# A change to a kernel

A Trainium2 kernel in Tile for eight cores. Each change is traced through the code before it is run; then its result is given, and at the end why.

## The inputs

From the reference program:

~~~python
kernel_name = 'mk_prb_d1_jaxref_r4_54702a'
~~~

The reference program's inputs, by name, type and shape, before any split over the cores:

~~~text
L0_attn_x: bfloat16 [2, 1024, 512]
L0_attn_wq: bfloat16 [512, 512]
L0_attn_bq: bfloat16 [512]
L0_attn_wk: bfloat16 [512, 512]
L0_attn_bk: bfloat16 [512]
L0_attn_wv: bfloat16 [512, 512]
L0_attn_bv: bfloat16 [512]
L0_attn_wo: bfloat16 [512, 512]
L0_attn_bo: bfloat16 [512]
L0_ffn_W_router: bfloat16 [512, 8]
L0_ffn_W_gate: bfloat16 [512, 1376]
L0_ffn_W_up: bfloat16 [512, 1376]
L0_ffn_W_down: bfloat16 [1376, 512]
L0_ffn_sA_gate: bfloat16 [512, 8]
L0_ffn_sB_gate: bfloat16 [8, 1376]
L0_ffn_sA_up: bfloat16 [512, 8]
L0_ffn_sB_up: bfloat16 [8, 1376]
L0_ffn_sA_down: bfloat16 [1376, 8]
L0_ffn_sB_down: bfloat16 [8, 512]
L0_ffn_A_gate: bfloat16 [8, 512, 8]
L0_ffn_B_gate: bfloat16 [8, 8, 1376]
L0_ffn_A_up: bfloat16 [8, 512, 8]
L0_ffn_B_up: bfloat16 [8, 8, 1376]
L0_ffn_A_down: bfloat16 [8, 1376, 8]
L0_ffn_B_down: bfloat16 [8, 8, 512]
L0_ffn_expert_bias: bfloat16 [8]
~~~

## The kernel

This version passes the check below.

~~~python
import concourse.bass as bass
import concourse.tile as tile
from concourse import mybir
from concourse.masks import make_identity
from concourse.libnrt import (
    PhysicalAddress,
    get_dma_mask_from_physical,
    logical_to_physical_core_id,
)
BF = mybir.dt.bfloat16
F32 = mybir.dt.float32
ALU = mybir.AluOpType
ACTF = mybir.ActivationFunctionType
AX = mybir.AxisListType
D = 512
H = 16
DFF = 1376
FM = 1280
FT = DFF - FM
BLK = [(0, 256, 2), (256, 512, 4), (768, 608, 4)]
TILES = [(b, slice(j, 128 * n, n), 128) for b, (_, _, n) in enumerate(BLK) for j in range(n)] + [(2, slice(512, 608), FT)]
NT = len(TILES)
OFF = [0, 2, 6]
PAIRS = [(0, 1), (2, 3), (4, 5), (6, 7), (8, 9), (10,)]
T = 2
E8 = 8
def input_shard_spec():
    sq = (("core_a", "core_b"), "hbm")
    return {
        "L0_attn_x": ("core_a", ("core_b", "hbm"), None),
        "L0_attn_wq": sq,
        "L0_attn_wk": sq,
        "L0_attn_wv": sq,
        "L0_attn_wo": sq,
    }
def kernel(tc, ins, outs):
    nc = tc.nc
    a = lambda n: ins["L0_attn_" + n]
    f = lambda n: ins["L0_ffn_" + n]
    out = outs[0]
    groups = [list(range(8))]
    with (
        tc.tile_pool(name="w", bufs=1) as wp,
        tc.tile_pool(name="s", bufs=1) as sp,
        tc.tile_pool(name="tmp", bufs=2) as tp,
        tc.tile_pool(name="ps", bufs=1, space=bass.MemoryType.PSUM) as pp,
    ):
        def bank(shape, dtype, tag, bufs):
            return pp.tile(shape, dtype, tag=tag, name=tag, bufs=bufs)
        def cols(k):
            return slice(256 * (k // 2) + k % 2, 256 * (k // 2) + 256, 2)
        with tc.manual_schedule():
            body(nc, tc, wp, sp, tp, bank, cols, a, f, out, groups)
def body(nc, tc, wp, sp, tp, bank, cols, a, f, out, groups):
    ones = sp.tile([128, 256], BF, name="ones")
    nc.vector.memset(ones[:], 1.0)
    ident = sp.tile([128, 128], BF, name="ident")
    make_identity(nc, ident[:])
    eps = sp.tile([128, 1], F32, name="eps")
    nc.vector.memset(eps[:], 1e-5)
    expo = sp.tile([128, 1], F32, name="expo")
    sd = sp.tile([128, T], F32, name="sd")
    mask = sp.tile([128, 128], BF, name="mask")
    nc.vector.memset(mask[:], 0.0)
    for q in range(4):
        nc.vector.memset(mask[32 * q : 32 * q + 32, 32 * q : 32 * q + 32], 1.0)
    wsel = sp.tile([128, T, 9], F32, name="wsel")
    nc.vector.memset(wsel[:, :, 0:1], 0.125)
    lans = sp.tile([128, T, 4, 32], BF, name="lans")
    nc.vector.memset(lans[:], 0.0)
    pid = nc.vector.partition_id()
    va_sb = sp.tile([128, T, 4, 130], BF, name="va_sb")
    nc.vector.memset(va_sb[:, :, :, 128:130], 1.0)
    x_sb = sp.tile([128, T, D], BF, name="x_sb")
    x_v = a("x")[:, :, :].rearrange("b (p t) d -> p (b t) d", t=T)
    nc.sync.dma_start(out=x_sb[:, 0, :], in_=x_v[:, 0, :])
    ws_sb = wp.tile([128, 4, 256], BF, name="ws_sb")
    def load_ws(i, eng=nc.sync):
        eng.dma_start(out=ws_sb[:, i, :], in_=a(("wk", "wv", "wq", "wo")[i])[:, :])
    load_ws(0, nc.scalar)
    nc.scalar.activation(expo[:], eps[:], ACTF.Sqrt)
    A_raw = wp.tile([128, 18, 4, 8], BF, name="A_raw")
    def load_a(i, nm):
        for h in range(2):
            nc.sync.dma_start(
                out=A_raw[:, 8 * i : 8 * i + 8, 2 * h : 2 * h + 2, :].rearrange("p e k r -> p e (k r)"),
                in_=f("A_" + nm)[:, 256 * h : 256 * h + 256, :].rearrange("e (p k) r -> p e (k r)", k=2),
            )
        nc.sync.dma_start(
            out=A_raw[:, 16 + i, :, :].rearrange("p (h k) r -> p h (k r)", h=2),
            in_=f("sA_" + nm)[:, :].rearrange("(h p k) r -> p h (k r)", h=2, k=2),
        )
    W_sb = {}
    for nm in ("gate", "up"):
        W_sb[nm] = [wp.tile([128, 4, c], BF, name=f"W_{nm}{b}") for b, (_, c, _) in enumerate(BLK)]
    def load_w(b, nm, eng):
        base, c, _ = BLK[b]
        for h in range(2):
            eng.dma_start(
                out=W_sb[nm][b][:, 2 * h : 2 * h + 2, :],
                in_=f("W_" + nm)[256 * h : 256 * h + 256, base : base + c].rearrange("(p k) f -> p k f", k=2),
            )
    Bx = wp.tile([128, DFF], BF, name="Bx")
    Bs = wp.tile([128, DFF], BF, name="Bs")
    nc.sync.dma_start(out=x_sb[:, 1, :], in_=x_v[:, 1, :])
    load_ws(1)
    load_ws(2)
    bk_row = wp.tile([1, D], BF, name="bk_row")
    nc.sync.dma_start(out=bk_row[:], in_=a("bk")[:].rearrange("(o c) -> o c", o=1))
    load_w(0, "up", nc.gpsimd)
    load_w(0, "gate", nc.sync)
    eb_sb = wp.tile([128, E8], BF, name="eb_sb")
    wall = [wp.tile([128, 8, 256], BF, name=f"wall{i}") for i in range(4)]
    first = tc.collective(replica_groups=groups, shared_outs=[w[:] for w in wall[0:3]], sems=3)
    cc = first.__enter__()
    wr_sb = wp.tile([128, 4, E8], BF, name="wr_sb")
    nc.gpsimd.dma_start(
        out=wr_sb[:].rearrange("p (h k) e -> p h (k e)", h=2),
        in_=f("W_router")[:, :].rearrange("(h p k) e -> p h (k e)", h=2, k=2),
    )
    cc.wait_entry_barrier(synchronizes=[w[:] for w in wall[0:3]])
    load_ws(3)
    nc.sync.dma_start(out=eb_sb[:], in_=f("expert_bias")[:].rearrange("(o c) -> o c", o=1).to_broadcast([128, E8]))
    warm = bank([128, 256], F32, "g", 2)
    def keep_warm(n):
        for i in range(n):
            nc.tensor.matmul(warm[:], lhsT=ones[:, 0:128], rhs=ones[:], start=True, stop=True)
    keep_warm(10)
    st = sp.tile([128, T, 6], F32, name="st")
    mv = sp.tile([128, T, 2], F32, name="mv")
    rstd = sp.tile([128, T], F32, name="rstd")
    nrstd = sp.tile([128, T], F32, name="nrstd")
    nmean = sp.tile([128, T], F32, name="nmean")
    xn = sp.tile([128, T, D], BF, name="xn")
    xT = sp.tile([128, 4, T, 128], BF, name="xT")
    xnT = sp.tile([128, 4, T, 128], BF, name="xnT")
    def transpose_x(src, t, tag):
        ps = bank([128, 4, 128], BF, tag, 2)
        for k in range(4):
            nc.tensor.transpose(ps[:, k, :], src[:, t, cols(k)], ident[:])
        return ps
    wsT = [wp.tile([128, 2, 128], BF, name=f"wsT{i}") for i in range(4)]
    def transpose_ws(i):
        ps = bank([128, 2, 128], BF, "tr", 2)
        for kk in range(2):
            nc.tensor.transpose(ps[:, kk, :], ws_sb[:, i, kk::2], ident[:])
        return ps
    def share(cc, i, sem):
        return cc.remote_dma_broadcast_einops(
            wall[i][:], wsT[i][:].rearrange("p k c -> p (k c)"), remote_sem=sem, repeat="R p c -> S p R c"
        )
    wv4 = [w[:].rearrange("p (j h) (k c) -> p j h k c", h=2, k=2) for w in wall]
    def sq_rhs(i, k):
        return wv4[i][:, :, k // 2, k % 2, :]
    def sq_lhsT(i, k, j):
        return wv4[i][:, j, k // 2, k % 2, :]
    def xn_of(t):
        nc.vector.reciprocal(rstd[:, t : t + 1], sd[:, t : t + 1])
        nc.vector.tensor_scalar(
            xn[:, t, :], x_sb[:, t, :], mv[:, t, 0:1], rstd[:, t : t + 1], ALU.subtract, ALU.mult
        )
    def gu_bank(nm, tag=None):
        return bank([128, 2, 256], F32, tag or ("g" if nm == "gate" else "u"), 2)
    def gu_mm(nm, i, ps, s_, first):
        for jx, j in enumerate(PAIRS[i]):
            b, cs_, rows = TILES[j]
            for k in range(4):
                nc.tensor.matmul(
                    ps[0:rows, jx, s_],
                    lhsT=W_sb[nm][b][:, k, cs_],
                    rhs=xnT[:, k, :, :].rearrange("p t c -> p (t c)")[:, s_],
                    start=(first and jx == 0 and k == 0),
                    stop=False,
                )
    def gu_main(nm, i, tag=None):
        ps = gu_bank(nm, tag)
        gu_mm(nm, i, ps, slice(0, 256), True)
        return ps
    H0, H1 = slice(0, 128), slice(128, 256)
    wps = transpose_ws(0)
    nc.scalar.copy(wsT[0][:], wps[:])
    nc.vector.bn_stats(st[:, 0, :], x_sb[:, 0, :])
    nc.vector.bn_aggr(mv[:, 0, :], st[:, 0, :])
    nc.scalar.activation(sd[:, 0:1], mv[:, 0, 1:2], ACTF.Sqrt, bias=eps[:])
    nc.vector.bn_stats(st[:, 1, :], x_sb[:, 1, :])
    xn_of(0)
    nc.vector.bn_aggr(mv[:, 1, :], st[:, 1, :])
    xps = [transpose_x(x_sb, 0, "misc")]
    keep_warm(2)
    wps = transpose_ws(1)
    nc.scalar.copy(wsT[1][:], wps[:])
    xps.append(transpose_x(x_sb, 1, "misc"))
    nc.scalar.activation(sd[:, 1:2], mv[:, 1, 1:2], ACTF.Sqrt, bias=eps[:])
    xn_of(1)
    ps = transpose_x(xn, 0, "u")
    nc.scalar.copy(xnT[:, :, 0, :], ps[:])
    wps = transpose_ws(2)
    nc.scalar.copy(wsT[2][:], wps[:])
    kps = []
    for t in range(T):
        kp = bank([128, D], F32, "g" if t == 0 else "tr", 2)
        kps.append(kp)
        if t == 0:
            nc.tensor.matmul(kp[:], lhsT=ones[0:1, 0:128], rhs=bk_row[:], start=True, stop=False)
            ps = transpose_x(xn, 1, "tr")
            nc.vector.tensor_copy(xnT[:, :, 1, :], ps[:])
    nc.tensor.matmul(kps[1][:], lhsT=ones[0:1, 0:128], rhs=bk_row[:], start=True, stop=False)
    G, U = {}, {}
    U[0] = gu_bank("up")
    gu_mm("up", 0, U[0], H0, True)
    nc.scalar.copy(xT[:, :, 0, :], xps[0][:])
    nc.vector.tensor_copy(xT[:, :, 1, :], xps[1][:])
    nc.scalar.activation(expo[:], eps[:], ACTF.Exp)
    G[0] = gu_bank("gate")
    gu_mm("gate", 0, G[0], H0, True)
    gu_mm("up", 0, U[0], H1, False)
    rl = bank([128, 3, E8], F32, "misc", 2)
    for k in range(4):
        nc.tensor.matmul(rl[:, 2, :], lhsT=ones[:, 0:128], rhs=wr_sb[:, k, :], start=(k == 0), stop=(k == 3))
    for t in range(T):
        for k in range(4):
            nc.tensor.matmul(rl[:, t, :], lhsT=xT[:, k, t, :], rhs=wr_sb[:, k, :], start=(k == 0), stop=(k == 3))
    gu_mm("gate", 0, G[0], H1, False)
    incs = [share(cc, i, cc.sems[i]) for i in range(2)]
    bq_sb = wp.tile([128, 4], BF, name="bq_sb")
    with nc.allow_non_contiguous_dma(reason="bias column"):
        nc.gpsimd.dma_start(out=bq_sb[:], in_=a("bq")[:].rearrange("(j p) -> p j", p=128))
    incs.append(share(cc, 2, cc.sems[2]))
    nc.gpsimd.memset(A_raw[0:1, 0, 0, 0:1], 0.0)
    load_a(0, "gate")
    load_a(1, "up")
    for i in range(3):
        cc.wait_inc(cc.sems[i], incs[i], acquire=[wall[i][:]])
    first.__exit__(None, None, None)
    load_w(1, "gate", nc.sync)
    load_w(1, "up", nc.sync)
    for i, nm in enumerate(("gate", "up")):
        nc.sync.dma_start(out=Bx[64 * i : 64 * i + 64, :], in_=f("B_" + nm)[:, :, :].rearrange("e r f -> (e r) f"))
        for q in range(2):
            r0 = 64 * i + 32 * q
            nc.sync.dma_start(out=Bs[r0 : r0 + 8, :], in_=f("sB_" + nm)[:, :])
    load_w(2, "gate", nc.sync)
    load_w(2, "up", nc.sync)
    bv_c = wp.tile([128, 4, 32], BF, name="bv_c")
    for q in range(4):
        src = a("bv")[:].rearrange("(o j q e) -> o q j e", o=1, q=4, e=32)[:, q, :, :]
        nc.sync.dma_start(out=bv_c[32 * q : 32 * q + 32, :, :], in_=src.to_broadcast([32, 4, 32]))
    nc.vector.tensor_scalar(nmean[:], mv[:, :, 0], -1.0, None, ALU.mult)
    nc.vector.tensor_scalar(nrstd[:], rstd[:], -1.0, None, ALU.mult)
    cs = sp.tile([128, E8], F32, name="cs")
    nc.vector.tensor_copy(cs[:], rl[:, 2, :])
    lg = sp.tile([128, T, E8], F32, name="lg")
    ex = sp.tile([128, T, E8], F32, name="ex")
    for t in range(T):
        nc.vector.scalar_tensor_tensor(lg[:, t, :], cs[:], nmean[:, t : t + 1], rl[:, t, :], ALU.mult, ALU.add)
    for t in range(T):
        nc.vector.tensor_scalar(lg[:, t, :], lg[:, t, :], nrstd[:, t : t + 1], 80.0, ALU.mult, ALU.min)
    nc.scalar.activation(ex[:], lg[:], ACTF.Exp)
    sc = sp.tile([128, T, E8], F32, name="sc")
    nc.vector.tensor_scalar(ex[:], ex[:], 1.0, None, ALU.add)
    nc.vector.reciprocal(sc[:], ex[:])
    bi = sp.tile([128, T, E8], F32, name="bi")
    nc.vector.tensor_tensor(bi[:], sc[:], eb_sb[:].unsqueeze(1).to_broadcast([128, T, E8]), ALU.add)
    m8 = sp.tile([128, T, 8], F32, name="m8")
    rp = sp.tile([128, T, 8], F32, name="rp")
    for t in range(T):
        nc.vector.max(m8[:, t, :], bi[:, t, :])
    nc.vector.memset(m8[:, :, 2:8], -3.0e38)
    for t in range(T):
        nc.vector.match_replace(rp[:, t, :], m8[:, t, :], bi[:, t, :], 3.0e38)
    wps = transpose_ws(3)
    nc.scalar.copy(wsT[3][:], wps[:])
    kk_sb = sp.tile([128, T, D], BF, name="kk_sb")
    for t in range(T):
        kp = kps[t]
        for k in range(4):
            nc.tensor.matmul(kp[:], lhsT=xnT[:, k, t, :], rhs=sq_rhs(0, k), start=False, stop=(k == 3))
        r = tp.tile([128, D], F32, name="kr")
        e = tp.tile([128, D], F32, name="ke")
        nc.scalar.activation(r[:], kp[:], ACTF.Relu, scale=-1.0)
        nc.scalar.activation(e[:], r[:], ACTF.Exp, scale=-1.0)
        nc.vector.scalar_tensor_tensor(kk_sb[:, t, :], kp[:], 1.0, e[:], ALU.add, ALU.max)
        if t == 0:
            sel = sp.tile([128, T, E8], F32, name="sel")
            nc.vector.tensor_tensor(sel[:], rp[:], bi[:], ALU.not_equal)
            nc.vector.tensor_tensor(sel[:], sel[:], sc[:], ALU.mult)
            sm = sp.tile([128, T], F32, name="sm")
            nc.vector.tensor_reduce(sm[:], sel[:], AX.X, ALU.add)
            nc.vector.tensor_scalar(sm[:], sm[:], 1e-8, 8.0, ALU.add, ALU.mult)
            rs = sp.tile([128, T], F32, name="rs")
            nc.vector.reciprocal(rs[:], sm[:])
            nc.vector.tensor_tensor(
                wsel[:, :, 1:9], sel[:], rs[:].unsqueeze(2).to_broadcast([128, T, E8]), ALU.mult
            )
    for t in range(T):
        vp = bank([128, 4, 128], F32, "u" if t == 0 else "misc", 2)
        for k in range(4):
            nc.tensor.matmul(vp[:], lhsT=xnT[:, k, t, :], rhs=sq_rhs(1, k), start=(k == 0), stop=(k == 3))
        nc.scalar.copy(va_sb[:, t, :, 0:128], vp[:])
    bqn = sp.tile([128, 4], F32, name="bqn")
    bqp = sp.tile([128, 4], F32, name="bqp")
    nc.vector.tensor_scalar(bqn[:], bq_sb[:], -1.0, None, ALU.mult)
    nc.vector.tensor_scalar(bqp[:], bq_sb[:], 1.0, None, ALU.add)
    qT = sp.tile([128, 4, T * 128], BF, name="qT")
    def q_mm(jj):
        qp = bank([128, 2, 256], F32, ("tr", "misc")[jj], 2)
        for j in range(2):
            jb = jj * 2 + j
            for k in range(4):
                nc.tensor.matmul(
                    qp[:, j, :], lhsT=sq_lhsT(2, k, jb), rhs=xnT[:, k, :, :], start=(k == 0), stop=(k == 3)
                )
        return qp
    def q_elu(jj, qp):
        r = tp.tile([128, 2, 256], F32, name="kr")
        e = tp.tile([128, 2, 256], F32, name="ke")
        for j in range(2):
            nc.scalar.activation(r[:, j, :], qp[:, j, :], ACTF.Relu, scale=-1.0, bias=bqn[:, 2 * jj + j : 2 * jj + j + 1])
        nc.scalar.activation(e[:], r[:], ACTF.Exp, scale=-1.0)
        for j in range(2):
            jb = jj * 2 + j
            nc.vector.scalar_tensor_tensor(
                qT[:, jb, :], qp[:, j, :], bqp[:, jb : jb + 1], e[:, j, :], ALU.add, ALU.max
            )
    kv_my = sp.tile([128, 4, 33], BF, name="kv_my")
    kv_all = sp.tile([128, 8, 4 * 33], BF, name="kv_all")
    DB = BLK + [(FM, FT, 1)]
    wd_sb = [wp.tile([min(128, c), n, D], BF, name=f"wd{b}") for b, (_, c, n) in enumerate(DB)]
    q0 = q_mm(0)
    for jj in range(2):
        kvp = bank([128, 2, 130], F32, "misc", 2)
        for j in range(2):
            jb = jj * 2 + j
            for t in range(T):
                nc.tensor.matmul(
                    kvp[:, j, :],
                    lhsT=kk_sb[:, t, jb * 128 : jb * 128 + 128],
                    rhs=va_sb[:, t, jb, :],
                    start=(t == 0),
                    stop=(t == T - 1),
                )
        copy = nc.vector.tensor_copy if jj == 0 else nc.scalar.copy
        for q in range(4):
            s = slice(32 * q, 32 * q + 32)
            copy(kv_my[s, 2 * jj : 2 * jj + 2, 0:32], kvp[s, :, 32 * q : 32 * q + 32])
        copy(kv_my[:, 2 * jj : 2 * jj + 2, 32:33], kvp[:, :, 128:129])
    lap = bank([128, T, 144], F32, "tr", 2)
    for t in range(T):
        for k in range(4):
            nc.tensor.matmul(
                lap[:, t, :], lhsT=xnT[:, k, t, :], rhs=A_raw[:, :, k, :], start=(t == 0 and k == 0), stop=(t == 1 and k == 3)
            )
    lan = sp.tile([128, T, 128], BF, name="lan")
    for t in range(T):
        nc.vector.tensor_tensor(
            lan[:, t, :].rearrange("p (g e r) -> p g e r", g=2, e=8),
            lap[:, t, 0:128].rearrange("p (g e r) -> p g e r", g=2, e=8),
            wsel[:, t, 1:9].unsqueeze(1).unsqueeze(3).to_broadcast([128, 2, 8, 8]),
            ALU.mult,
        )
        nc.vector.tensor_scalar(
            lans[:, t, :, 0:8].rearrange("p (g a) r -> p g a r", g=2),
            lap[:, t, 128:144].rearrange("p (g r) -> p g r", g=2).unsqueeze(2).to_broadcast([128, 2, 2, 8]),
            0.125,
            None,
            ALU.mult,
        )
    q1 = q_mm(1)
    q_elu(0, q0)
    G[1] = gu_main("gate", 1)
    lat = bank([128, 2, T, 128], BF, "tr", 2)
    for t in range(T):
        nc.tensor.transpose(lat[:, 0, t, :], lan[:, t, :], ident[:])
        nc.tensor.transpose(lat[:, 1, t, :], lans[:, t, :, :].rearrange("p g r -> p (g r)"), ident[:])
    la = sp.tile([128, 2, 256], BF, name="la")
    nc.vector.tensor_copy(la[:].rearrange("p i c -> p (i c)"), lat[:].rearrange("p i t c -> p (i t c)"))
    q_elu(1, q1)
    U[1] = gu_main("up", 1)
    hT = [sp.tile([128, 2, 256], BF, name=f"hT{i}") for i in range(len(PAIRS))]
    def bcols(t, j):
        b, cs_, _ = TILES[j]
        return t[:, slice(BLK[b][0] + cs_.start, BLK[b][0] + cs_.stop, cs_.step)]
    def lora(ia, ib, s_=slice(0, 256)):
        for i in (ia, ib):
            for jx, j in enumerate(PAIRS[i]):
                rows = TILES[j][2]
                for ps, r0 in ((G[i], 0), (U[i], 64)):
                    nc.tensor.matmul(
                        ps[0:rows, jx, s_],
                        lhsT=bcols(Bx, j)[r0 : r0 + 64, :],
                        rhs=la[r0 : r0 + 64, 0, s_],
                        start=False,
                        stop=False,
                    )
        for jx in range(2):
            for q, i in enumerate((ia, ib)):
                if jx < len(PAIRS[i]):
                    j = PAIRS[i][jx]
                    rows = TILES[j][2]
                    for ps, r0 in ((G[i], 32 * q), (U[i], 64 + 32 * q)):
                        nc.tensor.matmul(
                            ps[0:rows, jx, s_],
                            lhsT=bcols(Bs, j)[r0 : r0 + 8, :],
                            rhs=la[r0 : r0 + 8, 1, s_],
                            start=False,
                            stop=(jx == len(PAIRS[i]) - 1),
                        )
    def act(ia, ib, s_=slice(0, 256)):
        for i in (ia, ib):
            n, rows = len(PAIRS[i]), TILES[PAIRS[i][0]][2]
            sg = tp.tile([128, 2, 256], F32, name="sg")
            nc.scalar.activation(sg[0:rows, 0:n, s_], G[i][0:rows, 0:n, s_], ACTF.Silu)
            nc.vector.tensor_tensor(hT[i][0:rows, 0:n, s_], sg[0:rows, 0:n, s_], U[i][0:rows, 0:n, s_], ALU.mult)
    lora(0, 1)
    act(0, 1)
    with tc.collective(replica_groups=groups, shared_outs=[wall[3][:], kv_all[:]], sems=2) as cc:
        inckv = cc.remote_dma_broadcast_einops(
            kv_all[:], kv_my[:].rearrange("p j e -> p (j e)"), remote_sem=cc.sems[0], repeat="R p c -> S p R c"
        )
        cc.wait_inc(cc.sems[0], inckv, acquire=[kv_all[:]])
        inco = share(cc, 3, cc.sems[1])
        for b in (1, 2, 3):
            nc.gpsimd.memset(wd_sb[b][0:1, 0, 0:1], 0.0)
        cc.wait_inc(cc.sems[1], inco, acquire=[wall[3][:]])
    for b, (base, c, n) in enumerate(DB):
        p = min(128, c)
        rows = slice(base, base + p * n)
        nc.sync.dma_start(out=wd_sb[b][:], in_=f("W_down")[rows, :].rearrange("(p j) d -> p j d", j=n))
    Ad_sb = []
    Bd_sb = wp.tile([72, D], BF, name="Bd_sb")
    with nc.allow_non_contiguous_dma(reason="narrow factors"):
        for b, (base, c, n) in enumerate(DB):
            p = min(128, c)
            rows = slice(base, base + p * n)
            t = wp.tile([p, 9, n, 8], BF, name=f"Ad{b}")
            nc.sync.dma_start(out=t[:, 0, :, :], in_=f("sA_down")[rows, :].rearrange("(p j) r -> p j r", j=n))
            nc.sync.dma_start(out=t[:, 1:9, :, :], in_=f("A_down")[:, rows, :].rearrange("e (p j) r -> p e j r", j=n))
            Ad_sb.append(t)
    nc.sync.dma_start(out=Bd_sb[0:8, :], in_=f("sB_down")[:, :])
    nc.sync.dma_start(out=Bd_sb[8:72, :], in_=f("B_down")[:, :, :].rearrange("e r d -> (e r) d"))
    bo_b = wp.tile([128, D], BF, name="bo_b")
    nc.sync.dma_start(out=bo_b[:], in_=a("bo")[:].rearrange("(o c) -> o c", o=1).to_broadcast([128, D]))
    kvs = sp.tile([128, 4, 33], F32, name="kvs")
    base = (pid // 4) * 4
    nc.vector.tensor_reduce(
        kvs[:], kv_all[:, bass.ds(base, 4), :].rearrange("p r (j e) -> p j e r", j=4), AX.X, ALU.add
    )
    kvk = sp.tile([128, 4, 132], BF, name="kvk")
    kvf = sp.tile([128, 4, 32], F32, name="kvf")
    nc.vector.tensor_tensor(kvf[:], bv_c[:], kvs[:, :, 32:33].to_broadcast([128, 4, 32]), ALU.mult)
    nc.vector.tensor_tensor(kvf[:], kvf[:], kvs[:, :, 0:32], ALU.add)
    nc.vector.tensor_tensor(
        kvk[:, :, 0:128].rearrange("p j (q e) -> p j q e", q=4),
        kvf[:].unsqueeze(2).to_broadcast([128, 4, 4, 32]),
        mask[:].rearrange("p (q e) -> p q e", q=4).unsqueeze(1).to_broadcast([128, 4, 4, 32]),
        ALU.mult,
    )
    nc.vector.tensor_tensor(
        kvk[:, :, 128:132],
        mask[:, 0:128:32].unsqueeze(1).to_broadcast([128, 4, 4]),
        kvs[:, :, 32:33].to_broadcast([128, 4, 4]),
        ALU.mult,
    )
    xb = sp.tile([128, T, D], F32, name="xb")
    for t in range(T):
        nc.gpsimd.tensor_tensor(xb[:, t, :], x_sb[:, t, :], bo_b[:], ALU.add)
    G[2] = gu_main("gate", 2, "misc")
    U[2] = gu_main("up", 2, "misc")
    G[3] = gu_main("gate", 3)
    U[3] = gu_main("up", 3)
    oT = sp.tile([128, 4, 256], BF, name="oT")
    o_sb = sp.tile([128, T, 4, 4, 32], BF, name="o_sb")
    den = bank([128, T, 4, 4], F32, "g", 2)
    num = [bank([128, 4, 128], F32, "tr", 2) for t in range(T)]
    for t in range(T):
        for j in range(4):
            q_ = qT[:, j, 128 * t : 128 * t + 128]
            nc.tensor.matmul(den[:, t, j, :], lhsT=q_, rhs=kvk[:, j, 128:132], start=True, stop=True)
            nc.tensor.matmul(num[t][:, j, :], lhsT=q_, rhs=kvk[:, j, 0:128], start=True, stop=True)
    rd = sp.tile([128, T, 4, 4], F32, name="rd")
    nc.vector.tensor_scalar(rd[:], den[:], 1e-8, None, ALU.add)
    nc.vector.reciprocal(rd[:], rd[:])
    def o_mul(t):
        nc.vector.tensor_tensor(
            o_sb[:, t, :, :, :],
            num[t][:].rearrange("p j (q e) -> p j q e", q=4),
            rd[:, t, :, :].unsqueeze(3).to_broadcast([128, 4, 4, 32]),
            ALU.mult,
        )
    o_mul(0)
    lora(2, 3)
    act(2, 3)
    o_mul(1)
    CH = [(0, 0, 512), (1, 0, 256), (1, 256, 256)]
    GR = [(1, 4), (4, 8)]
    mine = [sp.tile([128, n], BF, name=f"mine{c}") for c, (_, _, n) in enumerate(CH)]
    every = [sp.tile([128, 8, n], BF, name=f"every{c}") for c, (_, _, n) in enumerate(CH)]
    h2n = sp.tile([128, T, 72], BF, name="h2n")
    h2 = sp.tile([72, 256], BF, name="h2")
    def h_of(j, t):
        return hT[j // 2][0 : TILES[j][2], j % 2, 128 * t : 128 * t + 128]
    def out_attn(c, op):
        t, c0, n = CH[c]
        for k in range(4):
            r = sq_rhs(3, k)[:, c0 // 128 : (c0 + n) // 128, :]
            nc.tensor.matmul(op[:], lhsT=oT[:, k, 128 * t : 128 * t + 128], rhs=r, start=False, stop=False)
    def out_ffn(c, op, j0, j1):
        t, c0, n = CH[c]
        for j in range(j0, j1):
            b, _, rows = TILES[j]
            w = wd_sb[3][:, 0, c0 : c0 + n] if rows == FT else wd_sb[b][:, j - OFF[b], c0 : c0 + n]
            nc.tensor.matmul(op[:], lhsT=h_of(j, t), rhs=w, start=(j == 0), stop=False)
    def lora_down(t):
        h2p = bank([128, 72], F32, "misc", 2)
        for j, (b, _, rows) in enumerate(TILES):
            w = Ad_sb[3][:, :, 0, :] if rows == FT else Ad_sb[b][:, :, j - OFF[b], :]
            nc.tensor.matmul(h2p[:], lhsT=h_of(j, t), rhs=w, start=(j == 0), stop=(j == NT - 1))
        nc.vector.tensor_tensor(
            h2n[:, t, :].rearrange("p (e r) -> p e r", e=9),
            h2p[:].rearrange("p (e r) -> p e r", e=9),
            wsel[:, t, :].unsqueeze(2).to_broadcast([128, 9, 8]),
            ALU.mult,
        )
    def turn_h2(t):
        ps = bank([72, 128], BF, "misc", 2)
        nc.tensor.transpose(ps[:], h2n[:, t, :], ident[:])
        nc.scalar.copy(h2[:, 128 * t : 128 * t + 128], ps[:])
    def finish(c, op):
        t, c0, n = CH[c]
        nc.tensor.matmul(op[:], lhsT=h2[:, 128 * t : 128 * t + 128], rhs=Bd_sb[:, c0 : c0 + n], start=False, stop=True)
        nc.vector.tensor_tensor(mine[c][:], op[:], xb[:, t, c0 : c0 + n], ALU.add)
    def out_bank(c):
        return bank([128, CH[c][2]], F32, "tr", 2)
    def turn_o(t):
        ps = bank([128, 4, 128], BF, "g", 2)
        o_f = o_sb[:, t, :, :, :].rearrange("p j q e -> p (j q e)")
        for k in range(4):
            nc.tensor.transpose(ps[:, k, :], o_f[:, cols(k)], ident[:])
        nc.scalar.copy(oT[:, :, 128 * t : 128 * t + 128], ps[:])
    def last_gu(nm, i, t):
        (G if nm == "gate" else U)[i] = ps = gu_bank(nm, "misc" if i == 5 else None)
        gu_mm(nm, i, ps, (H0, H1)[t], True)
    last_gu("gate", 4, 0)
    last_gu("up", 4, 0)
    op = out_bank(0)
    out_ffn(0, op, 0, 2)
    last_gu("gate", 5, 0)
    last_gu("up", 5, 0)
    lora(4, 5, H0)
    act(4, 5, H0)
    turn_o(0)
    out_ffn(0, op, 2, 8)
    out_attn(0, op)
    lora_down(0)
    out_ffn(0, op, 8, NT)
    turn_h2(0)
    last_gu("gate", 4, 1)
    finish(0, op)
    last_gu("up", 4, 1)
    last_gu("gate", 5, 1)
    last_gu("up", 5, 1)
    lora(4, 5, H1)
    act(4, 5, H1)
    turn_o(1)
    op1 = out_bank(1)
    out_ffn(1, op1, 0, 8)
    out_attn(1, op1)
    lora_down(1)
    out_ffn(1, op1, 8, NT)
    turn_h2(1)
    op2 = out_bank(2)
    out_ffn(2, op2, 0, 4)
    finish(1, op1)
    out_ffn(2, op2, 4, NT)
    out_attn(2, op2)
    finish(2, op2)
    out_v = out[:, :, :].flatten_outer_dims().rearrange("(r p t) d -> t p r d", r=8, t=T)
    with tc.collective(replica_groups=groups, shared_outs=[e[:] for e in every], sems=len(CH) * len(GR)) as cc:
        for arm in tc.SwitchCoreId([mybir.EngineType.Pool, mybir.EngineType.SP], n=128):
            rank = arm.logical % 8
            root = arm.logical - rank
            if rank == 0:
                cc.wait_entry_barrier(synchronizes=[e[:] for e in every])
                for c, (t, c0, n) in enumerate(CH):
                    nc.sync.dma_start(out=out_v[t][:, 0, c0 : c0 + n], in_=mine[c][:])
                    for g, (r0, r1) in enumerate(GR):
                        inc = 0
                        for r in range(r0, r1):
                            src = logical_to_physical_core_id(root + r, arm.node_id_4)
                            inc += get_dma_mask_from_physical(src, int(arm) % 128).bit_count()
                        cc.wait_inc(cc.sems[2 * c + g], inc, acquire=[every[c][:, r0:r1, :]])
                        nc.sync.dma_start(out=out_v[t][:, r0:r1, c0 : c0 + n], in_=every[c][:, r0:r1, :])
            else:
                dst = logical_to_physical_core_id(root, arm.node_id_4)
                pa = PhysicalAddress.from_phys(dst)
                m = get_dma_mask_from_physical(int(arm) % 128, dst)
                for c in range(len(CH)):
                    cc.remote_dma(
                        every[c][:, rank, :],
                        mine[c][:],
                        remote_sem=cc.sems[2 * c + (rank >= GR[1][0])],
                        pid=pa.pnc,
                        routing_id=pa.rid,
                        dma_engine_mask=m,
                    )
~~~

## The check

Each version is built for the chip and then run in the instruction-level simulator with its race detector on. The run must end, and the outputs must be finite and agree with the reference within bounds. A version can fail by a data race, a semaphore race, a deadlock, NaN or inf, wrong values, a read of memory that it has not written, or a refusal by the build. The simulator fills memory that was never written with NaN and refuses most reads of bytes that still belong to an earlier tile. Tile gives a tile its slot at its first write; tiles of one tag take their slots in the order in which the code first writes them, while other ready work may be reordered; a deadlock over slots is found when the kernel is built. The race detector takes semaphore waits and drains, with what follows from them, as order. Queue order serves between TensorE's matmuls and transposes, except in the row-tile case below; on another engine it does not order a compute instruction's write after an earlier compute instruction's read, whatever the distance. It also counts as data races, when nothing orders them, two engines on one PSUM bank and 32-partition quadrant, reads included; two matmuls from different row tiles of one tiling mode into one bank and quadrant; and two Pool instructions in which different Q7 cores both read or both write the same 16 partitions, the cores being counted from each operand's start partition. A wait on an engine's compute instruction covers its earlier compute instructions. Most reads of SBUF or PSUM bytes last written under another tensor's name are refused, padding included.

## Change 1, to the kernel above

~~~diff
--- before.py
+++ after.py
@@ -66,8 +66,6 @@
         nc.vector.memset(mask[32 * q : 32 * q + 32, 32 * q : 32 * q + 32], 1.0)
     wsel = sp.tile([128, T, 9], F32, name="wsel")
     nc.vector.memset(wsel[:, :, 0:1], 0.125)
-    lans = sp.tile([128, T, 4, 32], BF, name="lans")
-    nc.vector.memset(lans[:], 0.0)
     pid = nc.vector.partition_id()
     va_sb = sp.tile([128, T, 4, 130], BF, name="va_sb")
     nc.vector.memset(va_sb[:, :, :, 128:130], 1.0)
@@ -79,15 +77,15 @@
         eng.dma_start(out=ws_sb[:, i, :], in_=a(("wk", "wv", "wq", "wo")[i])[:, :])
     load_ws(0, nc.scalar)
     nc.scalar.activation(expo[:], eps[:], ACTF.Sqrt)
-    A_raw = wp.tile([128, 18, 4, 8], BF, name="A_raw")
+    A_raw = wp.tile([128, 2, 9, 4, 8], BF, name="A_raw")
     def load_a(i, nm):
         for h in range(2):
             nc.sync.dma_start(
-                out=A_raw[:, 8 * i : 8 * i + 8, 2 * h : 2 * h + 2, :].rearrange("p e k r -> p e (k r)"),
+                out=A_raw[:, i, 1:9, 2 * h : 2 * h + 2, :].rearrange("p e k r -> p e (k r)"),
                 in_=f("A_" + nm)[:, 256 * h : 256 * h + 256, :].rearrange("e (p k) r -> p e (k r)", k=2),
             )
         nc.sync.dma_start(
-            out=A_raw[:, 16 + i, :, :].rearrange("p (h k) r -> p h (k r)", h=2),
+            out=A_raw[:, i, 0, :, :].rearrange("p (h k) r -> p h (k r)", h=2),
             in_=f("sA_" + nm)[:, :].rearrange("(h p k) r -> p h (k r)", h=2, k=2),
         )
     W_sb = {}
@@ -100,9 +98,7 @@
                 out=W_sb[nm][b][:, 2 * h : 2 * h + 2, :],
                 in_=f("W_" + nm)[256 * h : 256 * h + 256, base : base + c].rearrange("(p k) f -> p k f", k=2),
             )
-    Bx = wp.tile([128, DFF], BF, name="Bx")
-    Bs = wp.tile([128, DFF], BF, name="Bs")
-    nc.sync.dma_start(out=x_sb[:, 1, :], in_=x_v[:, 1, :])
+    B_sb = {nm: wp.tile([72, DFF], BF, name="B_" + nm) for nm in ("gate", "up")}
     load_ws(1)
     load_ws(2)
     bk_row = wp.tile([1, D], BF, name="bk_row")
@@ -193,7 +189,8 @@
     nc.scalar.activation(sd[:, 1:2], mv[:, 1, 1:2], ACTF.Sqrt, bias=eps[:])
     xn_of(1)
     ps = transpose_x(xn, 0, "u")
-    nc.scalar.copy(xnT[:, :, 0, :], ps[:])
+    for h in range(2):
+        nc.scalar.copy(xnT[:, 2 * h : 2 * h + 2, 0, :], ps[:, 2 * h : 2 * h + 2, :])
     wps = transpose_ws(2)
     nc.scalar.copy(wsT[2][:], wps[:])
     kps = []
@@ -204,10 +201,10 @@
             nc.tensor.matmul(kp[:], lhsT=ones[0:1, 0:128], rhs=bk_row[:], start=True, stop=False)
             ps = transpose_x(xn, 1, "tr")
             nc.vector.tensor_copy(xnT[:, :, 1, :], ps[:])
-    nc.tensor.matmul(kps[1][:], lhsT=ones[0:1, 0:128], rhs=bk_row[:], start=True, stop=False)
     G, U = {}, {}
     U[0] = gu_bank("up")
     gu_mm("up", 0, U[0], H0, True)
+    nc.tensor.matmul(kps[1][:], lhsT=ones[0:1, 0:128], rhs=bk_row[:], start=True, stop=False)
     nc.scalar.copy(xT[:, :, 0, :], xps[0][:])
     nc.vector.tensor_copy(xT[:, :, 1, :], xps[1][:])
     nc.scalar.activation(expo[:], eps[:], ACTF.Exp)
@@ -226,7 +223,7 @@
     with nc.allow_non_contiguous_dma(reason="bias column"):
         nc.gpsimd.dma_start(out=bq_sb[:], in_=a("bq")[:].rearrange("(j p) -> p j", p=128))
     incs.append(share(cc, 2, cc.sems[2]))
-    nc.gpsimd.memset(A_raw[0:1, 0, 0, 0:1], 0.0)
+    nc.gpsimd.memset(A_raw[0:1, 0, 1, 0, 0:1], 0.0)
     load_a(0, "gate")
     load_a(1, "up")
     for i in range(3):
@@ -234,17 +231,15 @@
     first.__exit__(None, None, None)
     load_w(1, "gate", nc.sync)
     load_w(1, "up", nc.sync)
-    for i, nm in enumerate(("gate", "up")):
-        nc.sync.dma_start(out=Bx[64 * i : 64 * i + 64, :], in_=f("B_" + nm)[:, :, :].rearrange("e r f -> (e r) f"))
-        for q in range(2):
-            r0 = 64 * i + 32 * q
-            nc.sync.dma_start(out=Bs[r0 : r0 + 8, :], in_=f("sB_" + nm)[:, :])
-    load_w(2, "gate", nc.sync)
-    load_w(2, "up", nc.sync)
+    for nm in ("gate", "up"):
+        nc.sync.dma_start(out=B_sb[nm][0:8, :], in_=f("sB_" + nm)[:, :])
+        nc.sync.dma_start(out=B_sb[nm][8:72, :], in_=f("B_" + nm)[:, :, :].rearrange("e r f -> (e r) f"))
     bv_c = wp.tile([128, 4, 32], BF, name="bv_c")
     for q in range(4):
         src = a("bv")[:].rearrange("(o j q e) -> o q j e", o=1, q=4, e=32)[:, q, :, :]
         nc.sync.dma_start(out=bv_c[32 * q : 32 * q + 32, :, :], in_=src.to_broadcast([32, 4, 32]))
+    load_w(2, "gate", nc.sync)
+    load_w(2, "up", nc.sync)
     nc.vector.tensor_scalar(nmean[:], mv[:, :, 0], -1.0, None, ALU.mult)
     nc.vector.tensor_scalar(nrstd[:], rstd[:], -1.0, None, ALU.mult)
     cs = sp.tile([128, E8], F32, name="cs")
@@ -303,7 +298,7 @@
     nc.vector.tensor_scalar(bqp[:], bq_sb[:], 1.0, None, ALU.add)
     qT = sp.tile([128, 4, T * 128], BF, name="qT")
     def q_mm(jj):
-        qp = bank([128, 2, 256], F32, ("tr", "misc")[jj], 2)
+        qp = bank([128, 2, 256], F32, "tr", 2)
         for j in range(2):
             jb = jj * 2 + j
             for k in range(4):
@@ -344,35 +339,32 @@
             s = slice(32 * q, 32 * q + 32)
             copy(kv_my[s, 2 * jj : 2 * jj + 2, 0:32], kvp[s, :, 32 * q : 32 * q + 32])
         copy(kv_my[:, 2 * jj : 2 * jj + 2, 32:33], kvp[:, :, 128:129])
-    lap = bank([128, T, 144], F32, "tr", 2)
-    for t in range(T):
-        for k in range(4):
-            nc.tensor.matmul(
-                lap[:, t, :], lhsT=xnT[:, k, t, :], rhs=A_raw[:, :, k, :], start=(t == 0 and k == 0), stop=(t == 1 and k == 3)
-            )
-    lan = sp.tile([128, T, 128], BF, name="lan")
-    for t in range(T):
-        nc.vector.tensor_tensor(
-            lan[:, t, :].rearrange("p (g e r) -> p g e r", g=2, e=8),
-            lap[:, t, 0:128].rearrange("p (g e r) -> p g e r", g=2, e=8),
-            wsel[:, t, 1:9].unsqueeze(1).unsqueeze(3).to_broadcast([128, 2, 8, 8]),
-            ALU.mult,
-        )
-        nc.vector.tensor_scalar(
-            lans[:, t, :, 0:8].rearrange("p (g a) r -> p g a r", g=2),
-            lap[:, t, 128:144].rearrange("p (g r) -> p g r", g=2).unsqueeze(2).to_broadcast([128, 2, 2, 8]),
-            0.125,
-            None,
-            ALU.mult,
-        )
     q1 = q_mm(1)
     q_elu(0, q0)
+    lap = bank([128, T, 2, 9, 8], F32, "misc", 2)
+    for t in range(T):
+        for k in range(4):
+            nc.tensor.matmul(
+                lap[:, t, :, :, :].rearrange("p g e r -> p (g e) r"),
+                lhsT=xnT[:, k, t, :],
+                rhs=A_raw[:, :, :, k, :].rearrange("p g e r -> p (g e) r"),
+                start=(t == 0 and k == 0),
+                stop=(t == 1 and k == 3),
+            )
+    lan = sp.tile([128, T, 2, 72], BF, name="lan")
+    for t in range(T):
+        nc.vector.tensor_tensor(
+            lan[:, t, :, :].rearrange("p g (e r) -> p g e r", e=9),
+            lap[:, t, :, :, :],
+            wsel[:, t, :].unsqueeze(1).unsqueeze(3).to_broadcast([128, 2, 9, 8]),
+            ALU.mult,
+        )
     G[1] = gu_main("gate", 1)
-    lat = bank([128, 2, T, 128], BF, "tr", 2)
-    for t in range(T):
-        nc.tensor.transpose(lat[:, 0, t, :], lan[:, t, :], ident[:])
-        nc.tensor.transpose(lat[:, 1, t, :], lans[:, t, :, :].rearrange("p g r -> p (g r)"), ident[:])
-    la = sp.tile([128, 2, 256], BF, name="la")
+    lat = bank([72, 2, T, 128], BF, "misc", 2)
+    for t in range(T):
+        for g in range(2):
+            nc.tensor.transpose(lat[:, g, t, :], lan[:, t, g, :], ident[:])
+    la = sp.tile([72, 2, 256], BF, name="la")
     nc.vector.tensor_copy(la[:].rearrange("p i c -> p (i c)"), lat[:].rearrange("p i t c -> p (i t c)"))
     q_elu(1, q1)
     U[1] = gu_main("up", 1)
@@ -382,29 +374,15 @@
         return t[:, slice(BLK[b][0] + cs_.start, BLK[b][0] + cs_.stop, cs_.step)]
     def lora(ia, ib, s_=slice(0, 256)):
         for i in (ia, ib):
-            for jx, j in enumerate(PAIRS[i]):
-                rows = TILES[j][2]
-                for ps, r0 in ((G[i], 0), (U[i], 64)):
+            for g, (nm, ps) in enumerate((("gate", G[i]), ("up", U[i]))):
+                for jx, j in enumerate(PAIRS[i]):
                     nc.tensor.matmul(
-                        ps[0:rows, jx, s_],
-                        lhsT=bcols(Bx, j)[r0 : r0 + 64, :],
-                        rhs=la[r0 : r0 + 64, 0, s_],
+                        ps[0 : TILES[j][2], jx, s_],
+                        lhsT=bcols(B_sb[nm], j),
+                        rhs=la[:, g, s_],
                         start=False,
-                        stop=False,
+                        stop=(jx == len(PAIRS[i]) - 1),
                     )
-        for jx in range(2):
-            for q, i in enumerate((ia, ib)):
-                if jx < len(PAIRS[i]):
-                    j = PAIRS[i][jx]
-                    rows = TILES[j][2]
-                    for ps, r0 in ((G[i], 32 * q), (U[i], 64 + 32 * q)):
-                        nc.tensor.matmul(
-                            ps[0:rows, jx, s_],
-                            lhsT=bcols(Bs, j)[r0 : r0 + 8, :],
-                            rhs=la[r0 : r0 + 8, 1, s_],
-                            start=False,
-                            stop=(jx == len(PAIRS[i]) - 1),
-                        )
     def act(ia, ib, s_=slice(0, 256)):
         for i in (ia, ib):
             n, rows = len(PAIRS[i]), TILES[PAIRS[i][0]][2]
~~~

### Trace

Step 1. The hunks in order.
- 1: drops the tile `lans` and its memset.
- 2: `A_raw` becomes `[128, 2, 9, 4, 8]`; `load_a` writes experts to 1:9 and the shared factor to 0.
- 3: drops `Bx`, `Bs` and the line `nc.sync.dma_start(out=x_sb[:, 1, :], in_=x_v[:, 1, :])`; adds `B_sb` with two `[72, DFF]` tiles.
- 4: splits the ScalarE copy into `xnT[:, :, 0, :]` in two.
- 5: moves the bias matmul of `kps[1]` behind `gu_mm("up", 0, U[0], H0, True)`.
- 6: the Pool memset now hits `A_raw[0:1, 0, 1, 0, 0:1]`.
- 7: `B_sb` loads replace the `Bx`/`Bs` loads; block 2 of gate and up loads after `bv_c`.
- 8: both `q_mm` banks use tag `tr`.
- 9: `lap` and `lat` move to `misc`, `lan` becomes `[128, T, 2, 72]`, `la` becomes `[72, 2, 256]`.
- 10: `lora` issues one matmul of 72 rows per tile instead of a 64-row and an 8-row one.

Step 2. `lans`. Its former readers were the `tensor_scalar` with 0.125 and the second transpose into `lat`. Both are removed in hunk 9. The factor 0.125 must come from elsewhere: `nc.vector.memset(wsel[:, :, 0:1], 0.125)` stays, and the new multiply reads `wsel[:, t, :]` with nine columns. No reader of the dropped name is left.

Step 3. `A_raw`. Per partition it holds 2·9·4·8 = 576 elements, as 18·4·8 did. `load_a(0)` for h=0 writes `[0, 1:9, 0:2, :]`, for h=1 `[0, 1:9, 2:4, :]`, then `[0, 0, :, :]`; `load_a(1)` does the same at index 1. All 576 elements are written. The split of `(h k)` over the four k rows matches the `k` order of `cols(k)`: 256-row half, then parity. The memset of `[0:1, 0, 1, 0, 0:1]` lies inside the first load's 1:9 and 0:2 range, so it is overwritten by the h=0 load, with a write-after-write dependency that Tile tracks.

Step 4. The removed x load. Question: who now writes `x_sb[:, 1, :]`? The tile is `x_sb = sp.tile([128, T, D], BF, name="x_sb")` with T = 2. The first writer is `nc.sync.dma_start(out=x_sb[:, 0, :], in_=x_v[:, 0, :])`, whose destination is elements 0 to 511 of each partition, and which stays. Elements 512 to 1023 had one writer, the line that hunk 3 removes. Looking for a replacement: hunk 2 adds only `A_raw` lines, hunk 3 only `B_sb`, hunk 7 only `B_sb` and the moved `load_w(2, ...)`. The unchanged lines between hunks 2 and 3 are `load_w`'s definition and `W_sb`. No line writes t = 1.

Hunk headers agree that nothing is hidden: the offset is -2 at `-100,9 +98,7` and -4 at `-193,7 +189,8`, which is the three-for-one exchange of hunk 3 and no more.

Step 5. The readers of those bytes. In VectorE's order: `nc.vector.bn_stats(st[:, 0, :], x_sb[:, 0, :])` reads loaded data. Then `nc.vector.bn_stats(st[:, 1, :], x_sb[:, 1, :])` reads 512 bf16 elements per partition that nothing wrote. On TensorE, `xps.append(transpose_x(x_sb, 1, "misc"))` reads them too. Later `xn_of(1)` and the Pool add `xb[:, t, :]` for t = 1 read them. None of these is conditional. The pool has `bufs=1` and `x_sb` its own tag, so no earlier write under this name stands in the slot. The bytes are unwritten whatever the schedule.

Step 6. What would follow if the read went through: unwritten memory is NaN, so `mv[:, 1, :]`, `rstd`, `xn[:, 1, :]`, `xnT[:, :, 1, :]` and the output rows of t = 1 would be NaN. `kv_my` sums over t as well, so the attention of t = 0 would carry it too. The origin is the uninitialised read itself, which is earlier than any of these results.

Step 7. Remaining places. Split copy: h=0 writes k rows 0:2, h=1 rows 2:4, both from one `u` bank on one engine; full coverage.

Step 8. Moved bias matmul. First writes of tag `tr` run: ws0, ws1, ws2, `transpose_x(xn, 1)`, `kps[1]`, ws3, `q0`, `q1`, `num[0]`, `num[1]`. `kps[1]` needs the slot of ws2, freed by `nc.scalar.copy(wsT[2][:], wps[:])`, already issued. ws3 takes the slot of the xn transpose. `q0` follows the slot of `kps[1]` or ws3, whose reads by ScalarE and VectorE are issued before. `num` waits on `q_elu(0)` and `q_elu(1)`, both earlier in code. No cycle arises.

Step 9. Tag `misc`: two `xps`, `rl`, `vp` of t=1, two `kvp`, `lap`, `lat`, `G[2]`, `U[2]`. `lap` needs the first `kvp` released by VectorE copies, and `lat` the second by ScalarE copies; both sets precede in code. `G[2]` needs the `lan` multiplies and `U[2]` the copy into `la`. These too precede.

Step 10. `lap` uses 2·144 fp32 = 1152 bytes of a 2 KiB bank. Its only start is t=0, k=0. The Trainium skill's PSUM page states that a first matmul clears the bits of the whole bank over the quadrants written, so t=1 finds clear bits at its columns and overwrites on k=0, then adds. The `(g e)` merge is regular: g steps 288 elements, e steps 32, and 288 = 9·32. VectorE's multiply has one PSUM input and the other in SBUF, which is legal.

Step 11. `lat` is 2·2·128 bf16 = 1024 bytes on 72 partitions; each transpose has an even count of 128. `la` is written whole by one copy. `B_sb` rows 0:8 are the shared factor and 8:72 the experts in (e r) order, matching `lan` with e=0 shared. In `lora`, K = 72 from partition 0 for every matmul, so the former row tiles at 32, 64 and 96 disappear. `start=False` continues the groups opened by `gu_mm`. Values and banks close here.

Step 12. Weighing. The restructured low-rank path holds together. The certain fault is the lost load of `x_sb[:, 1, :]`, met at `bn_stats(st[:, 1, :], x_sb[:, 1, :])`. It depends on no timing. NaN in outputs is the consequence, ranked after the read. The forecast is a read of memory that was never written; the removal sits in a hunk of otherwise sound edits, so it is no debugging stub.

Verdict before the run: it reads memory that it has not written, or goes out of bounds (chance of passing: 2 in 100).

### Result

The version read memory that it had not written, or went out of bounds.

~~~text
concourse.bass_interp.WorkerFailure: Worker process crashed during simulation: 1 (exit code 1), 2 (exit code 1), 3 (exit code 1), 4 (exit code 1), 5 (exit code 1), 6 (exit code 1), 7 (exit code 1), 8 (exit code 1)
Worker 1 raised RuntimeError: Attempt to read data for sbuf tensor x_sb_131 (id: 14) accessed memory that's uninitialized
(The other workers' errors are in this exception's `raised`, and on stderr.)
~~~

## Trying a fix

Step 4 of the trace already found this fault: hunk 3 drops the only load of `x_sb[:, 1, :]`. The message names `x_sb_131`, which is that tile `x_sb`, as uninitialized; step 5 lists its readers. A repair has to supply that load again, ahead of them.

~~~diff
--- before.py
+++ after.py
@@ -100,4 +100,5 @@
             )
     B_sb = {nm: wp.tile([72, DFF], BF, name="B_" + nm) for nm in ("gate", "up")}
+    nc.sync.dma_start(out=x_sb[:, 1, :], in_=x_v[:, 1, :])
     load_ws(1)
     load_ws(2)
~~~

The restored load fills elements 512 to 1023 of each partition before `bn_stats(st[:, 1, :], x_sb[:, 1, :])` and the t = 1 transpose in program order, and Tile makes the readers wait for it. The tile keeps its size, so no space is added. What remains is a second fault that the early stop hid, in the `misc` slots, the merged `(g e)` patterns or the 72-row matmuls; steps 8 to 11 found none there, so a pass is likely. Chance of passing: 88 in 100.

The patched version passed the check.

The run confirms that the missing load was the only fault the check finds: the patched version ends with outputs within bounds, though it was not run on a chip. The patch cures the fault, giving bytes that are read their writer again. It adds no order beyond what that load needs and gives up no part of the change. The restructured low-rank path passed only as a whole; no run tested its hunks singly.

## Why change 1 failed

The read by `bn_stats(st[:, 1, :], x_sb[:, 1, :])` of bytes that nothing has written is refused whatever the schedule: a wait orders a read after a write, and here no write existed. Before the change, the second x load, issued just ahead of `load_ws(1)`, wrote `x_sb[:, 1, :]`.

A chip's results would be wrong too (not run): by the code, half of the core's x rows would be whatever SBUF held, and `kv_my`, summed over t and broadcast, carries that to other cores.

The trace in hindsight. Steps 4 and 5 decided it, and they hold.

Step 2 is false in "Its former readers were the `tensor_scalar` with 0.125": that instruction writes `lans` from `lap`; the only reader was the second transpose.

Step 8's "First writes of tag `tr` run" omits the three `out_bank` tiles. Step 9's `misc` list stops at `U[2]`, leaving out eight: four from `last_gu` with i = 5, two `h2p`, two from `turn_h2`.

The patched version's pass settles for the simulator the doubts on tags, `lap` and `lora`; the NaN of step 6 was not reached.

To carry over. When a change deletes a `dma_start` or any other instruction that writes a tile, list the slice it wrote. If a reader of that slice remains, look for another writer of it before the first such reader.
